# A change to a kernel

A Trainium2 kernel in Tile for eight cores. Each change is traced through the code before it is run; then its result is given, and at the end why.

## The inputs

From the reference program:

~~~python
kernel_name = 'mk_conv_preact_d2_conv_nchw16_c7ac28'
_drawn_inputs = setup_float32
def setup_float32(seed: int = 0):
    np.random.seed(seed)
    _w = jnp.asarray
    def _rec_inputs():
        import jax
        import jax.numpy as jnp
        _gk = jax.random.key(0)
        x = -0.000125 + 0.9999 * jax.random.normal(jax.random.fold_in(_gk, 1), (8, 16, 512, 512), jnp.float32)
        return x
    x = _rec_inputs()
    def _L0_conv_setup():
        import jax, jax.numpy as jnp
        import numpy as np
        from jax import lax
        K = 3
        P = 1
        _CONV_PAD = K - 1 - P
        def _rconv(a, w):
            return lax.conv_general_dilated(a, w, window_strides=(1, 1), padding=[(_CONV_PAD, _CONV_PAD), (_CONV_PAD, _CONV_PAD)], dimension_numbers=('NCHW', 'OIHW', 'NCHW'))
        key = jax.random.key(0)
        k1, k2, k3, k4, k5 = jax.random.split(key, 5)
        N, C_IN, C_OUT, H, W = (8, 16, 16, 512, 512)
        x = jax.random.normal(k1, (N, C_IN, H, W), dtype=jnp.float32)
        scale = 1.0 / np.sqrt(C_IN * K * K)
        w_real = jax.random.normal(k2, (C_IN, C_OUT, K, K), dtype=jnp.float32) * scale
        w_imag = jax.random.normal(k3, (C_IN, C_OUT, K, K), dtype=jnp.float32) * scale
        b_real = jax.random.normal(k4, (C_OUT,), dtype=jnp.float32) * scale
        b_imag = jax.random.normal(k5, (C_OUT,), dtype=jnp.float32) * scale
        return {'x': x, 'w_real': w_real, 'w_imag': w_imag, 'b_real': b_real, 'b_imag': b_imag}
    _L0_conv_all = _L0_conv_setup()
    _L0_conv_in = {k: v for k, v in _L0_conv_all.items() if k in ('w_real', 'w_imag', 'b_real', 'b_imag', )}
    del _L0_conv_all
    def _L1_conv_setup():
        import jax, jax.numpy as jnp
        import numpy as np
        from jax import lax
        KERNEL_SIZE = 15
        def _mean_filter(x, k):
            B, C, H, W = x.shape
            pad = k // 2
            kh = jnp.ones((1, 1, k, 1), x.dtype) / k
            kw = jnp.ones((1, 1, 1, k), x.dtype) / k
            xr = x.reshape(B * C, 1, H, W)
            y = lax.conv_general_dilated(xr, kh, (1, 1), [(pad, pad), (0, 0)])
            y = lax.conv_general_dilated(y, kw, (1, 1), [(0, 0), (pad, pad)])
            return y.reshape(B, C, H, W)
        key = jax.random.key(0)
        x = jax.random.normal(key, (8, 16, 512, 512), dtype=jnp.float32)
        return {'x': x}
    _L1_conv_all = _L1_conv_setup()
    _L1_conv_in = {k: v for k, v in _L1_conv_all.items() if k in ()}
    del _L1_conv_all
    return {
        "x": x,
        "L0_conv_w_real": _L0_conv_in["w_real"],
        "L0_conv_w_imag": _L0_conv_in["w_imag"],
        "L0_conv_b_real": _L0_conv_in["b_real"],
        "L0_conv_b_imag": _L0_conv_in["b_imag"],
    }
def setup_float32(seed=0):
    import zlib
    import numpy as np
    out = dict(_drawn_inputs(seed))
    spreads = {}
    factors = {'L0_conv_b_real': 200.0, 'L0_conv_b_imag': 200.0}
    for name, (base, spread) in spreads.items():
        noise = np.random.default_rng([zlib.crc32(name.encode()), seed]).standard_normal(out[name].shape)
        drawn = base * np.exp(spread * noise) if base else spread * noise
        out[name] = jnp.asarray(drawn.astype(out[name].dtype))
    for name, factor in factors.items():
        out[name] = (out[name] * factor).astype(out[name].dtype)
    return out
def setup_inputs():
    return {k: jnp.asarray(v).astype(jnp.bfloat16) for k, v in setup_float32(0).items()}
~~~

## The kernel

This version passes the check below.

~~~python
import ml_dtypes
import numpy as np
from concourse import bass, mybir
from concourse.libnrt import PhysicalAddress, get_dma_mask_from_physical, logical_to_physical_core_id
bf = mybir.dt.bfloat16
f32 = mybir.dt.float32
u16 = mybir.dt.uint16
ADD, SUB, MUL, POW = (mybir.AluOpType.add, mybir.AluOpType.subtract, mybir.AluOpType.mult, mybir.AluOpType.pow)
ACTF = mybir.ActivationFunctionType
IN_FLIGHT = 3
GROUPS = [list(range(8))]
H = 512
TH = 2 * np.pi / H
BOXR = 7
def tables():
    w = np.arange(256)
    kt = w.reshape(2, 128)
    Cf = np.zeros((128, 4, 2, 129))
    ve = 2 * np.arange(129)
    vo = 2 * np.arange(128) + 1
    for k in range(2):
        ang = TH * np.outer(kt[k], ve)
        Cf[:, k, 0, :] = np.cos(ang)
        Cf[:, k, 1, :] = -np.sin(ang)
        ang = TH * np.outer(kt[k], vo)
        Cf[:, 2 + k, 0, :128] = np.cos(ang)
        Cf[:, 2 + k, 1, :128] = -np.sin(ang)
    Cf[:, :, 1, 0][:, :2] = 0.0
    Cf[:, :2, 1, 128] = 0.0
    Ci = np.zeros((128, 2, 2, 256))
    a = np.arange(128)
    ang = TH * np.outer(2 * a, w)
    cw = np.where(a == 0, 1.0, 2.0)[:, None] / H
    Ci[:, 0, 0] = cw * np.cos(ang)
    Ci[:, 0, 1] = -2.0 / H * np.sin(ang)
    Ci[0, 0, 1] = ((-1.0) ** w) / H
    ang = TH * np.outer(2 * a + 1, w)
    Ci[:, 1, 0] = 2.0 / H * np.cos(ang)
    Ci[:, 1, 1] = -2.0 / H * np.sin(ang)
    ww = np.arange(H)
    Bf = (np.abs(ww[:, None] - ww[None, :]) <= BOXR).astype(float).reshape(4, 128, H)
    Bw = np.zeros((128, 4, 142))
    for k in range(4):
        lo, hi = max(0, 128 * k - 7), min(H, 128 * k + 135)
        Bw[:, k, :hi - lo] = Bf[k][:, lo:hi]
    Bh = np.zeros((128, 3, 128))
    for hin in range(121):
        for ho in range(114):
            Bh[hin, 0, ho] = abs(hin - ho) <= BOXR
    for hin in range(128):
        for ho in range(114):
            Bh[hin, 1, ho] = abs(hin - 7 - ho) <= BOXR
    for c in range(2):
        for hin in range(64):
            for ho in range(64):
                Bh[64 * c + hin, 2, 64 * c + ho] = abs(hin - ho) <= BOXR
    cs = np.zeros((8, 128, 2, 16))
    corr = np.zeros((8, 2, 2, 2, 16, 16, 2, 2, 16))
    Ms = np.zeros((8, 16, 8, 8, 3, 16))
    eye = np.eye(16)
    for r in range(8):
        for half in range(2):
            for g in range(16):
                for h2 in range(2):
                    th = TH * (64 * r + 32 * half + 2 * g + h2)
                    c, s = np.cos(th), np.sin(th)
                    for ri in range(2):
                        p0 = half * 64 + ri * 32 + h2 * 16
                        cs[r, p0:p0 + 16, 0, g] = c
                        cs[r, p0:p0 + 16, 1, g] = -s
                    for ro in range(2):
                        corr[r, half, 0, ro, :, g, ro, h2, :] = eye
                    corr[r, half, 1, 0, :, g, 0, h2, :] = c * eye
                    corr[r, half, 1, 1, :, g, 0, h2, :] = s * eye
                    corr[r, half, 1, 1, :, g, 1, h2, :] = c * eye
                    corr[r, half, 1, 0, :, g, 1, h2, :] = -s * eye
        for h8 in range(8):
            for t in range(8):
                th = TH * (64 * r + 8 * h8 + t)
                Ms[r, :, h8, t, 0, :] = eye
                Ms[r, :, h8, t, 1, :] = np.cos(th) * eye
                Ms[r, :, h8, t, 2, :] = np.sin(th) * eye
    p = np.arange(128)
    i = p % 16
    ri = (p // 32) % 2
    h2 = (p // 16) % 2
    mD = np.zeros((128, 2, 2))
    mO = np.zeros((128, 2, 2))
    mD[p, ri, h2] = 1.0
    mO[p, 1 - ri, h2] = np.where(ri == 0, 1.0, -1.0)
    I2 = np.zeros((128, 2, 2, 16))
    I2[p, ri, h2, i] = 1.0
    ind = (p[:, None] // 16 == i[None, :] // 2).astype(float)
    sel = np.zeros((8, 128, 128))
    for r in range(8):
        sel[r, 2 * r, :] = 1.0
    flag = np.zeros((8, 128, 1)); flag[0] = 1.0
    colm = np.zeros((128, 2))
    colm[:, 0] = 512.0 * (ri == 0)
    colm[:16, 1] = 512.0 * 512.0
    wcol = np.arange(H)
    cnt = np.minimum(wcol + BOXR, H - 1) - np.maximum(wcol - BOXR, 0) + 1
    edge = np.broadcast_to(15.0 - np.concatenate([cnt[:7], cnt[-7:]]), (128, 14))
    nCi = -Cf[:, :, 1, :]
    return dict(Cf=Cf.reshape(128, -1), Ci=Ci.reshape(128, -1), Bw=Bw.reshape(128, -1), Bh=Bh.reshape(128, -1),
                cs=cs.reshape(8, 128, 32), corr=corr.reshape(8, 128, 1024), Ms=Ms.reshape(8, 128, 384),
                mD=mD.reshape(128, 4), mO=mO.reshape(128, 4), I2=I2.reshape(128, 64), ind=ind, sel=sel, flag=flag,
                colm=colm, edge=edge, nCi=nCi.reshape(128, -1), eye=np.eye(128))
def input_shard_spec():
    return {"x": (None, None, ("core_a", "core_b", "hbm"), None)}
def kernel(tc, ins, outs):
    nc = tc.nc
    x, out = ins["x"], outs[0]
    wr_d, wi_d, br_d, bi_d = (ins["L0_conv_" + k] for k in ("w_real", "w_imag", "b_real", "b_imag"))
    NIMG = 8
    T = tables()
    def const_bf(key):
        return nc.inline_tensor(T[key].astype(ml_dtypes.bfloat16), name="tab_" + key)
    def const_f(key):
        return nc.inline_tensor(np.ascontiguousarray(T[key].astype(np.float32)), name="tab_" + key)
    pid = nc.sync.partition_id()
    recv = nc.dram_tensor("recv_out", [NIMG, 16, H, H], bf)
    from contextlib import ExitStack
    with ExitStack() as st:
        cp = st.enter_context(tc.sbuf_pool(name="consts", bufs=1))
        xp = st.enter_context(tc.sbuf_pool(name="xp", bufs=2))
        zp = st.enter_context(tc.sbuf_pool(name="zp", bufs=3))
        yp = st.enter_context(tc.sbuf_pool(name="yp", bufs=2))
        sp = st.enter_context(tc.sbuf_pool(name="sp", bufs=3))
        pbig = st.enter_context(tc.psum_pool(name="pbig", bufs=3))
        psml = st.enter_context(tc.psum_pool(name="psml", bufs=2))
        xns = {}
        def load_x(n):
            t_ = xp.tile([128, 8, H], bf, name="xn", bufs=3)
            nc.scalar.dma_start(out=t_[:].rearrange("p t w -> p (t w)"),
                                in_=x[n].rearrange("i h w -> (i h w)").rearrange("(p f) -> p f", p=128))
            xns[n] = t_
        load_x(0)
        def ld(key, shape, dt=bf, dyn=False):
            t_ = cp.tile(shape, dt, name="c_" + key)
            src = const_bf(key) if dt == bf else const_f(key)
            if dyn:
                nc.sync.dma_start(out=t_[:], in_=src[bass.ds(pid, 1)].rearrange("o p f -> (o p) f"))
            else:
                nc.sync.dma_start(out=t_[:], in_=src[:, :])
            return t_
        Ms = ld("Ms", [128, 384], dyn=True)
        eye = ld("eye", [128, 128])
        Cf = ld("Cf", [128, 4 * 2 * 129])
        wsr = cp.tile([128, 16, 9], bf, name="wsr")
        wsi = cp.tile([128, 16, 9], bf, name="wsi")
        for k in range(8):
            nc.sync.dma_start(out=wsr[16 * k:16 * k + 16], in_=wr_d.rearrange("i o a b -> i o (a b)"))
            nc.gpsimd.dma_start(out=wsi[16 * k:16 * k + 16], in_=wi_d.rearrange("i o a b -> i o (a b)"))
        cs = ld("cs", [128, 32], f32, dyn=True)
        mD = ld("mD", [128, 4], f32)
        mO = ld("mO", [128, 4], f32)
        ind = ld("ind", [128, 128], f32)
        colm = ld("colm", [128, 2], f32)
        I2 = ld("I2", [128, 64])
        nCi = ld("nCi", [128, 4 * 129])
        corr = ld("corr", [128, 1024], dyn=True)
        Ci = ld("Ci", [128, 1024])
        flag = ld("flag", [128, 1], f32, dyn=True)
        sel = ld("sel", [128, 128], f32, dyn=True)
        Bw = ld("Bw", [128, 4 * 142])
        Bh = ld("Bh", [128, 384])
        edge = ld("edge", [128, 14], f32)
        Cf4 = Cf[:].rearrange("p (k r v) -> p k r v", k=4, r=2)
        nCi3 = nCi[:].rearrange("p (k v) -> p k v", k=4)
        Ci4 = Ci[:].rearrange("p (a r w) -> p a r w", a=2, r=2)
        corr3 = corr[:].rearrange("p (g n) -> p g n", g=16)
        Bw3 = Bw[:].rearrange("p (k w) -> p k w", k=4)
        Bh3 = Bh[:].rearrange("p (v w) -> p v w", v=3)
        Ms3 = Ms[:].rearrange("p (t j) -> p t j", t=8)
        ones1 = cp.tile([128, 1], f32, name="ones1")
        nc.vector.memset(ones1[:], 1.0)
        ones128 = cp.tile([128, 128], f32, name="ones128")
        nc.vector.memset(ones128[:], 1.0)
        onerow = cp.tile([64, 128], bf, name="onerow")
        nc.vector.memset(onerow[:], 0.0)
        nc.vector.memset(onerow[0:1, :], 1.0)
        brow = cp.tile([64, 64], bf, name="brow")
        nc.vector.memset(brow[:], 0.0)
        nc.gpsimd.dma_start(out=brow[0:1, 0:16], in_=br_d[None, :])
        nc.gpsimd.dma_start(out=brow[0:1, 32:48], in_=bi_d[None, :])
        nc.vector.tensor_scalar(brow[:], brow[:], flag[0:64, 0:1], None, MUL)
        K = cp.tile([128, 16, 3, 64], bf, name="K")
        Wg = cp.tile([128, 3, 128], bf, name="Wg")
        def make_weights():
            comp = cp.tile([128, 6, 3, 16], f32, name="comp")
            for tap in range(3):
                def w_(s, ky):
                    return s[:, :, 3 * ky + 2 - tap]
                nc.vector.tensor_copy(comp[:, 0, tap, :], w_(wsr, 1))
                nc.vector.tensor_copy(comp[:, 1, tap, :], w_(wsi, 1))
                nc.vector.tensor_tensor(comp[:, 2, tap, :], w_(wsr, 0), w_(wsr, 2), ADD)
                nc.vector.tensor_tensor(comp[:, 3, tap, :], w_(wsi, 0), w_(wsi, 2), ADD)
                nc.vector.tensor_tensor(comp[:, 4, tap, :], w_(wsi, 2), w_(wsi, 0), SUB)
                nc.vector.tensor_tensor(comp[:, 5, tap, :], w_(wsr, 0), w_(wsr, 2), SUB)
            base = cp.tile([128, 3, 3, 4, 16], f32, name="wbase")
            tmpw = cp.tile([128, 12, 3, 16], f32, name="tmpw")
            for b in range(3):
                for n4 in range(4):
                    tw = tmpw[:, 4 * b + n4]
                    nc.vector.tensor_scalar(tw, comp[:, 2 * b + 1], mO[:, n4:n4 + 1], None, MUL)
                    nc.vector.scalar_tensor_tensor(base[:, b, :, n4, :], comp[:, 2 * b], mD[:, n4:n4 + 1], tw, MUL, ADD)
            basef = base[:].rearrange("p b t n o -> p b (t n o)")
            Kf = K[:].rearrange("p g t n -> p g (t n)")
            for g in range(16):
                tk = sp.tile([128, 192], f32, name="tk")
                nc.vector.scalar_tensor_tensor(tk[:], basef[:, 1], cs[:, g:g + 1], basef[:, 0], MUL, ADD)
                nc.vector.scalar_tensor_tensor(Kf[:, g], basef[:, 2], cs[:, 16 + g:17 + g], tk[:], MUL, ADD)
            nc.gpsimd.memset(Wg[:], 0.0)
            for c in range(4):
                j, ky = (1, 0) if c < 2 else (0, 2)
                rows = slice(32 * c, 32 * c + 16)
                for tap in range(3):
                    for ro in range(2):
                        if c % 2 == ro:
                            src, sg = wsr, -1.0 / 512
                        else:
                            src, sg = wsi, (1.0 if ro == 0 else -1.0) / 512
                        o0 = 32 * j + 16 * ro
                        nc.gpsimd.tensor_scalar(Wg[rows, tap, o0:o0 + 16], src[rows, :, 3 * ky + 2 - tap], sg, None, MUL)
            nc.gpsimd.tensor_copy(Wg[:, :, 64:128], Wg[:, :, 0:64])
        S = {}
        def evac(eng, out_, in_):
            if eng == "act":
                nc.scalar.copy(out_, in_)
            else:
                nc.vector.tensor_copy(out_, in_)
        def stage_a(n):
            xn = xns.pop(n)
            if n + 1 < NIMG:
                load_x(n + 1)
            pay = sp.tile([128, 196], u16, name="pay")
            payf = pay[:].bitcast(f32)
            junk = sp.tile([128, 8 * H], bf, name="junk", bufs=1)
            nc.scalar.activation(junk[:], xn[:].rearrange("p t w -> p (t w)"), ACTF.Square, accum_out=payf[:, 96:97])
            nc.vector.memset(payf[:, 97:98], 0.0)
            sd = xp.tile([128, 8, H], bf, name="sd", bufs=1)
            nc.vector.tensor_tensor(sd[:, :, 0:256], xn[:, :, 0:256], xn[:, :, 256:512], ADD)
            nc.vector.tensor_tensor(sd[:, :, 256:512], xn[:, :, 0:256], xn[:, :, 256:512], SUB)
            ps = psml.tile([128, 512], f32, name="sm")
            for k in range(4):
                for t in range(8):
                    nc.tensor.matmul(ps[:, 48 * k:48 * k + 48], lhsT=sd[:, t, 128 * k:128 * k + 128], rhs=Ms3[:, t, :],
                                     start=(t == 0), stop=(t == 7))
            nc.vector.tensor_copy(pay[:].bitcast(bf)[:, 0:192], ps[:, 0:192])
            r1 = sp.tile([128, 8, 196], u16, name="r1", bufs=2)
            with tc.collective(replica_groups=GROUPS, shared_outs=[r1[:]], sems=1, stream="st") as cc:
                inc = cc.remote_dma_broadcast_einops(r1[:], pay[:], remote_sem=cc.sems[0], repeat="R p f -> S p R f")
                cc.wait_inc(cc.sems[0], inc, acquire=[r1[:]])
            xT = xp.tile([128, 4, 1024], bf, name="xT", bufs=1)
            for tp in range(4):
                pt = psml.tile([128, 4, 256], bf, name="sm")
                for th in range(2):
                    for k in range(4):
                        nc.tensor.transpose(pt[:, k, 128 * th:128 * th + 128], sd[:, 2 * tp + th, 128 * k:128 * k + 128], eye[:])
                for th in range(2):
                    t = 2 * tp + th
                    nc.vector.tensor_copy(xT[:].rearrange("p k (h t i) -> p k h t i", h=8, t=8)[:, :, :, t, :],
                                          pt[:, :, 128 * th:128 * th + 128].rearrange("p k (i h) -> p k h i", i=16))
            Z = zp.tile([128, 16, 258], bf, name="Z", bufs=3)
            nc.gpsimd.memset(Z[:, :, 0:1], 0.0)
            for gp in range(8):
                pz = pbig.tile([128, 2, 512], f32, name="big")
                for gg in range(2):
                    g = 2 * gp + gg
                    for par in range(2):
                        c0, nn = (128, 129) if par == 0 else (0, 128)
                        for kk in range(2):
                            k = 2 * par + kk
                            for c in range(4):
                                half, ri = c // 2, c % 2
                                q0 = 32 * (half * 16 + g)
                                nc.tensor.matmul(pz[32 * c:32 * c + 32, gg, c0:c0 + nn], lhsT=xT[:, k, q0:q0 + 32],
                                                 rhs=Cf4[:, k, ri, 0:nn], start=(kk == 0), stop=(kk == 1),
                                                 tile_position=(0, 32 * c))
                evac("act", Z[:, 2 * gp:2 * gp + 2, 1:258], pz[:, :, 0:257])
            S[n] = dict(r1=r1, Z=Z)
        def stage_b(n):
            r1, Z = S[n]["r1"], S[n]["Z"]
            ss = sp.tile([128, 193], f32, name="ss", bufs=2)
            nc.vector.tensor_reduce(ss[:, 0:192], r1[:].bitcast(bf)[:, :, 0:192].rearrange("p r f -> p f r"), axis=mybir.AxisListType.X, op=ADD)
            nc.vector.tensor_reduce(ss[:, 192:193], r1[:].bitcast(f32)[:, :, 96:97].rearrange("p r f -> p f r"),
                                    axis=mybir.AxisListType.X, op=ADD)
            Sb = sp.tile([128, 4, 48], bf, name="Sb", bufs=2)
            nc.vector.tensor_copy(Sb[:], ss[:, 0:192])
            gsr = sp.tile([128, 8, 8, 2], f32, name="gsr", bufs=2)
            t16 = sp.tile([128, 8, 2], f32, name="t16", bufs=2)
            t8 = sp.tile([128, 8, 1], f32, name="t8", bufs=2)
            nc.vector.tensor_tensor(t16[:].rearrange("p a b -> p (a b)"), ss[:, 0:16], ss[:, 48:64], ADD)
            nc.vector.tensor_tensor(t8[:], t16[:, :, 0:1], t16[:, :, 1:2], ADD)
            nc.vector.tensor_copy(gsr[:], t8[:].unsqueeze(1).to_broadcast([128, 8, 8, 2]))
            pst = psml.tile([128, 512], f32, name="sm")
            nc.tensor.matmul(pst[:, 0:1], lhsT=gsr[:].rearrange("p a b c -> p (a b c)"), rhs=ones1[:], start=True, stop=True)
            nc.tensor.matmul(pst[:, 1:2], lhsT=ind[:], rhs=ss[:, 192:193], start=True, stop=True)
            v = sp.tile([128, 8], f32, name="v", bufs=3)
            nc.vector.tensor_scalar(v[:, 0:2], pst[:, 0:2], 1.0 / (2 * H * H), None, MUL)
            nc.vector.tensor_scalar(v[:, 2:3], v[:, 0:1], -1.0, None, MUL)
            nc.vector.scalar_tensor_tensor(v[:, 3:4], v[:, 0:1], v[:, 2:3], v[:, 1:2], MUL, ADD)
            nc.vector.tensor_scalar(v[:, 3:4], v[:, 3:4], 1e-5, None, ADD)
            nc.scalar.sqrt(v[:, 4:5], v[:, 3:4])
            nc.vector.reciprocal(v[:, 4:5], v[:, 4:5])
            rstd = v[:, 4:5]
            nc.vector.tensor_scalar(v[:, 5:7], colm[:], v[:, 0:1], None, MUL)
            nc.tensor.matmul(pst[:, 2:3], lhsT=sel[:], rhs=v[:, 0:1], start=True, stop=True)
            mg = sp.tile([128, 1], f32, name="mg", bufs=3)
            nc.vector.tensor_copy(mg[:], pst[:, 2:3])
            W = yp.tile([128, 16, 3, 64], bf, name="W", bufs=1)
            nc.vector.tensor_scalar(W[:].rearrange("p g t n -> p (g t n)"), K[:].rearrange("p g t n -> p (g t n)"), rstd, None, MUL)
            nc.vector.tensor_tensor(W[:, :, 1, :], W[:, :, 1, :], I2[:].unsqueeze(1).to_broadcast([128, 16, 64]), ADD)
            nc.vector.tensor_scalar(Z[:, :, 129:130], Z[:, :, 129:130], v[:, 5:6], None, SUB)
            pv = psml.tile([128, 512], f32, name="sm")
            nc.vector.memset(pv[:, 0:257], 0.0)
            for par in range(2):
                c0, nn = (128, 129) if par == 0 else (0, 128)
                for kk in range(2):
                    k = 2 * par + kk
                    a, z = (kk == 0), (kk == 1)
                    kw = dict(skip_group_check=True)
                    nc.tensor.matmul(pv[0:32, c0:c0 + nn], lhsT=Sb[:, k, 0:32], rhs=Cf4[:, k, 0, 0:nn], start=a, stop=z, tile_position=(0, 0), **kw)
                    nc.tensor.matmul(pv[32:64, c0:c0 + nn], lhsT=Sb[:, k, 0:32], rhs=Cf4[:, k, 1, 0:nn], start=a, stop=z, tile_position=(0, 32), **kw)
                    nc.tensor.matmul(pv[64:96, c0:c0 + nn], lhsT=Sb[:, k, 16:48], rhs=Cf4[:, k, 0, 0:nn], start=a, stop=False, tile_position=(0, 64), **kw)
                    nc.tensor.matmul(pv[96:128, c0:c0 + nn], lhsT=Sb[:, k, 16:48], rhs=Cf4[:, k, 1, 0:nn], start=a, stop=False, tile_position=(0, 96), **kw)
                    nc.tensor.matmul(pv[64:80, c0:c0 + nn], lhsT=Sb[:, k, 32:48], rhs=nCi3[:, k, 0:nn], start=False, stop=z, tile_position=(0, 64), **kw)
                    nc.tensor.matmul(pv[96:112, c0:c0 + nn], lhsT=Sb[:, k, 32:48], rhs=Cf4[:, k, 0, 0:nn], start=False, stop=z, tile_position=(0, 96), **kw)
            Sv = sp.tile([128, 258], bf, name="Sv", bufs=2)
            nc.vector.memset(Sv[:, 0:1], 0.0)
            nc.vector.tensor_scalar(Sv[:, 1:258], pv[:, 0:257], rstd, None, MUL)
            nc.vector.tensor_scalar(Sv[:, 129:130], pv[:, 128:129], v[:, 6:7], rstd, SUB, MUL)
            pg = psml.tile([128, 512], f32, name="sm")
            for vt, offs in ((0, (0, 129, 1)), (1, (129, 1, 130))):
                for tap in range(3):
                    nc.tensor.matmul(pg[:, 128 * vt:128 * vt + 128], lhsT=Wg[:, tap, :], rhs=Sv[:, offs[tap]:offs[tap] + 128],
                                     start=(tap == 0), stop=(tap == 2))
            nc.tensor.matmul(pg[:, 256:257], lhsT=Wg[:, 0, :], rhs=Sv[:, 128:129], start=True, stop=False)
            nc.tensor.matmul(pg[:, 256:257], lhsT=Wg[:, 1, :], rhs=Sv[:, 257:258], start=False, stop=True)
            G = sp.tile([128, 257], bf, name="G", bufs=2)
            nc.vector.tensor_copy(G[:], pg[:, 0:257])
            Y = yp.tile([128, 2, 16, 2, 64], bf, name="Y", bufs=1)
            for g4 in range(4):
                py = pbig.tile([128, 2, 512], f32, name="big")
                for gg in range(4):
                    g = 4 * g4 + gg
                    for vt, offs in ((0, (0, 129, 1)), (1, (129, 1, 130))):
                        o0 = gg * 128 + vt * 64
                        for tap in range(3):
                            for h in range(2):
                                r = slice(64 * h, 64 * h + 64)
                                nc.tensor.matmul(py[:, h, o0:o0 + 64], lhsT=Z[r, g, offs[tap]:offs[tap] + 128], rhs=W[r, g, tap, :],
                                                 start=(tap == 0), stop=False, tile_position=(64 * h, 0))
                        for h in range(2):
                            r = slice(64 * h, 64 * h + 64)
                            last = not (g == 0 and h == 0)
                            nc.tensor.matmul(py[:, h, o0:o0 + 64], lhsT=G[r, 128 * vt:128 * vt + 128], rhs=corr3[r, g, :],
                                             start=False, stop=last, tile_position=(64 * h, 0))
                            if not last:
                                nc.tensor.matmul(py[:, h, o0:o0 + 64], lhsT=onerow[:], rhs=brow[:], start=False, stop=True,
                                                 tile_position=(0, 0))
                evac("act", Y[:, :, 4 * g4:4 * g4 + 4].rearrange("p h g t n -> p h (g t n)"), py[:])
            pl = pbig.tile([128, 2, 512], f32, name="big")
            for g in range(16):
                o0 = 32 * g
                for h in range(2):
                    r = slice(64 * h, 64 * h + 64)
                    tp_ = (64 * h, 0)
                    last = not (g == 0 and h == 0)
                    nc.tensor.matmul(pl[0:1, h, o0:o0 + 32], lhsT=Z[r, g, 128:129], rhs=W[r, g, 0, 0:32], start=True, stop=False, tile_position=tp_)
                    nc.tensor.matmul(pl[0:1, h, o0:o0 + 32], lhsT=Z[r, g, 257:258], rhs=W[r, g, 1, 0:32], start=False, stop=False, tile_position=tp_)
                    nc.tensor.matmul(pl[0:1, h, o0:o0 + 32], lhsT=G[r, 256:257], rhs=corr3[r, g, 0:32], start=False, stop=last, tile_position=tp_)
                    if not last:
                        nc.tensor.matmul(pl[0:1, h, o0:o0 + 32], lhsT=onerow[:, 0:1], rhs=brow[:, 0:32], start=False, stop=True, tile_position=tp_)
            evac("act", Y[0:1, :, :, 0, 32:64], pl[0:1].rearrange("p h (g n) -> p h g n", g=16))
            X1 = yp.tile([128, 8, 4, 2, 64], bf, name="X1", bufs=2)
            for q in range(4):
                h, g0 = q // 2, 8 * (q % 2)
                pp = pbig.tile([128, 2, 512], f32, name="big")
                for wt in range(2):
                    for par in range(2):
                        for ri in range(2):
                            nc.tensor.matmul(pp[:, wt, 256 * par:256 * par + 256], lhsT=Ci4[:, par, ri, 128 * wt:128 * wt + 128],
                                             rhs=Y[:, h, g0:g0 + 8, par, 32 * ri:32 * ri + 32], start=(ri == 0), stop=(ri == 1))
                qs = sp.tile([128, 2, 256], bf, name="qs", bufs=2)
                evac("act", qs[:], pp[:, :, 256:512])
                for wt in range(2):
                    P_ = pp[:, wt, 0:256].rearrange("p (h c o) -> p c o h", h=16, c=8)
                    Q_ = qs[:, wt].rearrange("p (h c o) -> p c o h", h=16, c=8)
                    nc.vector.tensor_tensor(X1[:, :, wt, :, 16 * q:16 * q + 16], P_, Q_, ADD)
                    nc.vector.tensor_tensor(X1[:, :, 2 + wt, :, 16 * q:16 * q + 16], P_, Q_, SUB)
            r2 = yp.tile([128, 8, 512], bf, name="r2", bufs=2)
            with tc.collective(replica_groups=GROUPS, shared_outs=[r2[:]], sems=1, stream="a2a") as cc:
                inc = cc.remote_dma_broadcast_einops(r2[:], X1[:].rearrange("p c t o h -> p c (t o h)"), remote_sem=cc.sems[0],
                                                     rearrange="R p S f -> S p R f")
                cc.wait_inc(cc.sems[0], inc, acquire=[r2[:]])
            S[n] = dict(r2=r2, mg=mg)
        def stage_c(n):
            r2, mg = S[n]["r2"], S[n]["mg"]
            xr = xp.tile([128, 8, H], bf, name="xr", bufs=1)
            acc = sp.tile([128, 2], f32, name="acc", bufs=2)
            nc.vector.tensor_scalar(xr[:].rearrange("p k (r h) -> p k r h", r=8), r2[:].rearrange("p r (k h) -> p k r h", k=8),
                                    1.0, 0.0, MUL, ADD, accum_out=acc[:, 0:1])
            junk = sp.tile([128, 8 * H], bf, name="junk", bufs=1)
            nc.scalar.activation(junk[:], xr[:].rearrange("p k h -> p (k h)"), ACTF.Square, accum_out=acc[:, 1:2])
            pst = psml.tile([128, 512], f32, name="sm")
            nc.tensor.matmul(pst[:, 0:2], lhsT=ones128[:], rhs=acc[:], start=True, stop=True)
            v = sp.tile([128, 8], f32, name="v2", bufs=2)
            nc.vector.tensor_scalar(v[:, 0:2], pst[:, 0:2], 1.0 / (2 * H * H), None, MUL)
            nc.vector.tensor_scalar(v[:, 2:3], v[:, 0:1], -1.0, None, MUL)
            nc.vector.scalar_tensor_tensor(v[:, 3:4], v[:, 0:1], v[:, 2:3], v[:, 1:2], MUL, ADD)
            nc.vector.tensor_scalar(v[:, 3:4], v[:, 3:4], 1e-5, None, ADD)
            nc.scalar.sqrt(v[:, 4:5], v[:, 3:4])
            nc.vector.reciprocal(v[:, 4:5], v[:, 4:5])
            nc.vector.tensor_scalar(v[:, 5:6], v[:, 4:5], 1.0 / 225, None, MUL)
            nc.vector.tensor_scalar(v[:, 6:7], v[:, 5:6], v[:, 0:1], None, MUL)
            nc.vector.tensor_scalar(v[:, 7:8], v[:, 6:7], -15.0, None, MUL)
            ed = sp.tile([128, 14], f32, name="ed", bufs=2)
            nc.vector.tensor_scalar(ed[:], edge[:], v[:, 6:7], None, MUL)
            xk = xr[:].rearrange("p (t o) h -> p t o h", o=2)
            units = []
            for ch in range(2):
                for k in range(4):
                    lo = max(0, 114 * k - 7)
                    hi = 114 * k + 121
                    units.append(([(0, ch, lo, hi)], hi - lo, 114, 0 if k == 0 else 1, [(0, ch, 114 * k, 114 * k + 114)]))
            units.append(([(0, 0, 448, 512), (64, 1, 448, 512)], 128, 128, 2, [(0, 0, 448, 512), (64, 1, 448, 512)]))
            O = zp.tile([114, 8, H], bf, name="O", bufs=2)
            Ol = zp.tile([128, 1, H], bf, name="Ol", bufs=2)
            for u0 in range(0, 9, 2):
                us = units[u0:u0 + 2]
                px = pbig.tile([128, 2, 512], f32, name="big")
                xb = xp.tile([128, 2, H], bf, name="xb", bufs=3)
                for b, (lf, kk, m, var, rf) in enumerate(us):
                    for wt in range(4):
                        lo, hi = max(0, 128 * wt - 7), min(H, 128 * wt + 135)
                        cut = 128 * wt + 7 if wt else 0
                        for p0, ch, h0, h1 in lf:
                            rows, w_ = slice(p0, p0 + h1 - h0), xk[:, wt, ch, h0:h1]
                            if wt:
                                nc.tensor.matmul(px[rows, b, lo:cut], lhsT=w_, rhs=Bw3[:, wt, 0:cut - lo], start=False, stop=True,
                                                 skip_group_check=True)
                            nc.tensor.matmul(px[rows, b, cut:hi], lhsT=w_, rhs=Bw3[:, wt, cut - lo:hi - lo], start=True,
                                             stop=(wt == 3), skip_group_check=True)
                kmax = max(u[1] for u in us)
                if len({u[1] for u in us}) == 1:
                    parts = [(slice(0, len(us)), kmax)]
                else:
                    parts = [(slice(b, b + 1), u[1]) for b, u in enumerate(us)]
                for sl, kk in parts:
                    nc.scalar.activation(xb[0:kk, sl, :], px[0:kk, sl, :], ACTF.Identity, bias=v[0:kk, 7:8], scale=v[0:kk, 5:6])
                    nb = sl.stop - sl.start
                    for e0, c0 in ((0, 0), (7, H - 7)):
                        nc.gpsimd.tensor_tensor(xb[0:kk, sl, c0:c0 + 7], xb[0:kk, sl, c0:c0 + 7],
                                                ed[0:kk, e0:e0 + 7].unsqueeze(1).to_broadcast([kk, nb, 7]), ADD)
                po = pbig.tile([128, 2, 512], f32, name="big")
                for b, (lf, kk, m, var, rf) in enumerate(us):
                    nc.tensor.matmul(po[0:m, b, :], lhsT=Bh3[0:kk, var, 0:m], rhs=xb[0:kk, b, :], start=True, stop=False,
                                     skip_group_check=True)
                    for wt in range(4):
                        for p0, ch, h0, h1 in rf:
                            nc.tensor.matmul(po[p0:p0 + h1 - h0, b, 128 * wt:128 * wt + 128], lhsT=xk[:, wt, ch, h0:h1], rhs=eye[:],
                                             start=False, stop=(wt == 3), skip_group_check=True)
                if len(us) == 2:
                    nc.vector.tensor_scalar(O[:, u0:u0 + 2, :], po[0:114], mg[0:114, 0:1], None, ADD)
                else:
                    nc.vector.tensor_scalar(Ol[:, 0:1, :], po[:, 0:1], mg[:, 0:1], None, ADD)
            def main_rows(d, c0):
                return d[n, c0:c0 + 2, 0:456, :].rearrange("c (k p) w -> p c k w", p=114)
            O4 = O[:].rearrange("p (c k) w -> p c k w", c=2)
            with tc.collective(replica_groups=GROUPS, shared_outs=[recv[n]], sems=1, stream=f"out{n}") as cc:
                for arm in tc.SwitchCoreId([mybir.EngineType.Pool], n=128):
                    me = arm.logical % 8
                    base = arm.logical - me
                    phys = [logical_to_physical_core_id(base + r, arm.node_id_4, trn_type="TRN2") for r in range(8)]
                    if me == 0:
                        cc.wait_entry_barrier(synchronizes=[recv[n]])
                        cc.wait_inc(cc.sems[0], 3 * sum(bin(get_dma_mask_from_physical(q, phys[0])).count("1") for q in phys[1:]),
                                    acquire=[recv[n]])
                    else:
                        to = PhysicalAddress.from_phys(phys[0], node_id=arm.node_id_4)
                        kw = dict(remote_sem=cc.sems[0], pid=to.pnc, routing_id=to.rid,
                                  dma_engine_mask=get_dma_mask_from_physical(phys[me], phys[0]))
                        cc.remote_dma(main_rows(recv, 2 * me), O4, **kw)
                        for c in range(2):
                            cc.remote_dma(recv[n, 2 * me + c, 456:512, :], Ol[64 * c + 8:64 * c + 64, 0, :], **kw)
            with tc.If(pid == 0):
                sent = []
                def put(o_, i_):
                    d = nc.sync.dma_start(out=o_, in_=i_)
                    if len(sent) >= IN_FLIGHT:
                        tc.add_manual_dep(d.ins, sent[-IN_FLIGHT].ins.name,
                                          mybir.DependencyInfo(mybir.DependencyClass.Sync, mybir.DependencyReason.DATA),
                                          reason="few output stores in flight")
                    sent.append(d)
                for c in range(2):
                    put(out[n, c, 0:456, :].rearrange("(k p) w -> p k w", p=114), O4[:, c])
                    put(out[n, c, 456:512, :], Ol[64 * c + 8:64 * c + 64, 0, :])
                for c in range(2, 16):
                    put(out[n, c].rearrange("h w -> (h w)").rearrange("(p f) -> p f", p=128),
                        recv[n, c].rearrange("h w -> (h w)").rearrange("(p f) -> p f", p=128))
        stage_a(0)
        make_weights()
        stage_a(1)
        stage_b(0)
        for n in range(NIMG):
            if n + 2 < NIMG:
                stage_a(n + 2)
            if n + 1 < NIMG:
                stage_b(n + 1)
            stage_c(n)
~~~

## The check

Each version is built for the chip and then run in the instruction-level simulator with its race detector on. The run must end, and the outputs must be finite and agree with the reference within bounds. A version can fail by a data race, a semaphore race, a deadlock, NaN or inf, wrong values, a read of memory that it has not written, or a refusal by the build. The simulator fills memory that was never written with NaN and refuses most reads of bytes that still belong to an earlier tile. Tile gives a tile its slot at its first write; tiles of one tag take their slots in the order in which the code first writes them, while other ready work may be reordered; a deadlock over slots is found when the kernel is built.

## Change 1, to the kernel above

~~~diff
--- before.py
+++ after.py
@@ -56,7 +56,7 @@
                 Bh[64 * c + hin, 2, 64 * c + ho] = abs(hin - ho) <= BOXR
     cs = np.zeros((8, 128, 2, 16))
     corr = np.zeros((8, 2, 2, 2, 16, 16, 2, 2, 16))
-    Ms = np.zeros((8, 16, 8, 8, 3, 16))
+    Ms = np.zeros((8, 8, 16, 8, 3, 16))
     eye = np.eye(16)
     for r in range(8):
         for half in range(2):
@@ -76,10 +76,10 @@
                     corr[r, half, 1, 0, :, g, 1, h2, :] = -s * eye
         for h8 in range(8):
             for t in range(8):
-                th = TH * (64 * r + 8 * h8 + t)
-                Ms[r, :, h8, t, 0, :] = eye
-                Ms[r, :, h8, t, 1, :] = np.cos(th) * eye
-                Ms[r, :, h8, t, 2, :] = np.sin(th) * eye
+                th = TH * (64 * r + 8 * t + h8)
+                Ms[r, h8, :, t, 0, :] = eye
+                Ms[r, h8, :, t, 1, :] = np.cos(th) * eye
+                Ms[r, h8, :, t, 2, :] = np.sin(th) * eye
     p = np.arange(128)
     i = p % 16
     ri = (p // 32) % 2
@@ -90,7 +90,7 @@
     mO[p, 1 - ri, h2] = np.where(ri == 0, 1.0, -1.0)
     I2 = np.zeros((128, 2, 2, 16))
     I2[p, ri, h2, i] = 1.0
-    ind = (p[:, None] // 16 == i[None, :] // 2).astype(float)
+    ind = (i[:, None] // 2 == i[None, :] // 2).astype(float)
     sel = np.zeros((8, 128, 128))
     for r in range(8):
         sel[r, 2 * r, :] = 1.0
@@ -132,8 +132,9 @@
         xns = {}
         def load_x(n):
             t_ = xp.tile([128, 8, H], bf, name="xn", bufs=3)
-            nc.scalar.dma_start(out=t_[:].rearrange("p t w -> p (t w)"),
-                                in_=x[n].rearrange("i h w -> (i h w)").rearrange("(p f) -> p f", p=128))
+            for t in range(8):
+                eng = nc.sync if n == 0 and t % 2 else nc.scalar
+                eng.dma_start(out=t_[:, t, :], in_=x[n, :, 8 * t:8 * t + 8, :].rearrange("i h w -> h i w"))
             xns[n] = t_
         load_x(0)
         def ld(key, shape, dt=bf, dyn=False):
@@ -258,10 +259,7 @@
                 for th in range(2):
                     for k in range(4):
                         nc.tensor.transpose(pt[:, k, 128 * th:128 * th + 128], sd[:, 2 * tp + th, 128 * k:128 * k + 128], eye[:])
-                for th in range(2):
-                    t = 2 * tp + th
-                    nc.vector.tensor_copy(xT[:].rearrange("p k (h t i) -> p k h t i", h=8, t=8)[:, :, :, t, :],
-                                          pt[:, :, 128 * th:128 * th + 128].rearrange("p k (i h) -> p k h i", i=16))
+                evac("act" if tp % 2 else "dve", xT[:, :, 256 * tp:256 * tp + 256], pt[:])
             Z = zp.tile([128, 16, 258], bf, name="Z", bufs=3)
             nc.gpsimd.memset(Z[:, :, 0:1], 0.0)
             for gp in range(8):
@@ -278,7 +276,7 @@
                                 nc.tensor.matmul(pz[32 * c:32 * c + 32, gg, c0:c0 + nn], lhsT=xT[:, k, q0:q0 + 32],
                                                  rhs=Cf4[:, k, ri, 0:nn], start=(kk == 0), stop=(kk == 1),
                                                  tile_position=(0, 32 * c))
-                evac("act", Z[:, 2 * gp:2 * gp + 2, 1:258], pz[:, :, 0:257])
+                evac("act" if gp % 2 else "dve", Z[:, 2 * gp:2 * gp + 2, 1:258], pz[:, :, 0:257])
             S[n] = dict(r1=r1, Z=Z)
         def stage_b(n):
             r1, Z = S[n]["r1"], S[n]["Z"]
@@ -360,7 +358,7 @@
                             if not last:
                                 nc.tensor.matmul(py[:, h, o0:o0 + 64], lhsT=onerow[:], rhs=brow[:], start=False, stop=True,
                                                  tile_position=(0, 0))
-                evac("act", Y[:, :, 4 * g4:4 * g4 + 4].rearrange("p h g t n -> p h (g t n)"), py[:])
+                evac("act" if g4 % 2 else "dve", Y[:, :, 4 * g4:4 * g4 + 4].rearrange("p h g t n -> p h (g t n)"), py[:])
             pl = pbig.tile([128, 2, 512], f32, name="big")
             for g in range(16):
                 o0 = 32 * g
@@ -385,11 +383,10 @@
                                              rhs=Y[:, h, g0:g0 + 8, par, 32 * ri:32 * ri + 32], start=(ri == 0), stop=(ri == 1))
                 qs = sp.tile([128, 2, 256], bf, name="qs", bufs=2)
                 evac("act", qs[:], pp[:, :, 256:512])
-                for wt in range(2):
-                    P_ = pp[:, wt, 0:256].rearrange("p (h c o) -> p c o h", h=16, c=8)
-                    Q_ = qs[:, wt].rearrange("p (h c o) -> p c o h", h=16, c=8)
-                    nc.vector.tensor_tensor(X1[:, :, wt, :, 16 * q:16 * q + 16], P_, Q_, ADD)
-                    nc.vector.tensor_tensor(X1[:, :, 2 + wt, :, 16 * q:16 * q + 16], P_, Q_, SUB)
+                P_ = pp[:, :, 0:256].rearrange("p t (h c o) -> p c t o h", h=16, c=8)
+                Q_ = qs[:].rearrange("p t (h c o) -> p c t o h", h=16, c=8)
+                nc.vector.tensor_tensor(X1[:, :, 0:2, :, 16 * q:16 * q + 16], P_, Q_, ADD)
+                nc.vector.tensor_tensor(X1[:, :, 2:4, :, 16 * q:16 * q + 16], P_, Q_, SUB)
             r2 = yp.tile([128, 8, 512], bf, name="r2", bufs=2)
             with tc.collective(replica_groups=GROUPS, shared_outs=[r2[:]], sems=1, stream="a2a") as cc:
                 inc = cc.remote_dma_broadcast_einops(r2[:], X1[:].rearrange("p c t o h -> p c (t o h)"), remote_sem=cc.sems[0],
@@ -463,7 +460,10 @@
                             nc.tensor.matmul(po[p0:p0 + h1 - h0, b, 128 * wt:128 * wt + 128], lhsT=xk[:, wt, ch, h0:h1], rhs=eye[:],
                                              start=False, stop=(wt == 3), skip_group_check=True)
                 if len(us) == 2:
-                    nc.vector.tensor_scalar(O[:, u0:u0 + 2, :], po[0:114], mg[0:114, 0:1], None, ADD)
+                    if u0 % 4:
+                        nc.vector.tensor_scalar(O[:, u0:u0 + 2, :], po[0:114], mg[0:114, 0:1], None, ADD)
+                    else:
+                        nc.scalar.activation(O[:, u0:u0 + 2, :], po[0:114], ACTF.Identity, bias=mg[0:114, 0:1])
                 else:
                     nc.vector.tensor_scalar(Ol[:, 0:1, :], po[:, 0:1], mg[:, 0:1], None, ADD)
             def main_rows(d, c0):
~~~

### Trace

1. The hunks in order.
- `Ms` axes go from (core, 16, h8, t, 3, 16) to (core, h8, 16, t, 3, 16), and its angle from `8 * h8 + t` to `8 * t + h8`.
- `ind` rows go from `p // 16` to `i // 2`, with `i = p % 16`.
- `load_x`: one DMA becomes eight, into `t_[:, t, :]`; image 0 alternates scalar and sync queues. Tag `xn`, 3 slots, unchanged.
- `xT`: two permuting copies per `tp` become one straight copy, on ACT for odd `tp`. PSUM tag `sm`.
- `Z` evacuation: DVE for even `gp`. PSUM tag `big`.
- `Y` evacuation: DVE for even `g4`.
- `X1`: four `tensor_tensor` per `q` become two, over both `wt` at once.
- `O`: ACT for u0 = 0, 4; DVE for u0 = 2, 6. No collective or semaphore is touched.

2. Input layout. The local `x` has 64 rows per core: 16·64·512 / 128 = 4096 elements per partition. Formerly p = 8·channel + h8 held rows 8·h8 + t. The new source `x[n, :, 8 * t:8 * t + 8, :].rearrange("i h w -> h i w")` is [8, 16, 512], so p = 16·h + i and slot t holds row 8t + h. First t = 0 takes rows 0–7, t = 3 takes rows 24–31, t = 7 takes rows 56–63. Every row and all 128 partitions of all eight slots are written before `stage_a` reads `xn`.

3. Is this DMA legal? The destination is [128, 512] and the source [8, 16, 512], each 65,536 elements. The source's h step (512) and i step (64·512) cannot be merged. The destination takes partitions from dim 0 only, as required of SBUF. Outermost sizes 128 and 8 give k = 8 by the Trainium skill's rule in "DMA: Bandwidth & Descriptors", which compares the two sides' slowest dims and so permits different splits. Each run is 1024 bytes, far from the descriptor limit. Whether `dma_start` itself insists on equal shape tuples is not shown; that stays unknown and is not counted as a fault.

4. Do the tables follow the new layout? `Ms[r, h8, :, t, 0, :]` reshapes to partition 16·h8 + i and column 48t + 16·kind + j. Its angle uses row 64r + 8t + h8, which is the row in that slot: p = 37, t = 3 is h = 2, i = 5, row 26, and th uses 24 + 2. `Ms3[:, t, :]` still has 48 columns. The contraction sums over p, so `ps` keeps its meaning. The table agrees.

5. `ind`: the Square accumulator in `payf[:, 96:97]` is now per (h, channel) at p = 16h + i. The matmul needs rows whose channel pair equals the output's pair. Row 37 has i = 5, pair 2, and the new test gives 5 // 2 = 2. The other statistics, `gsr`, `sel`, `colm`, depend on channel columns and not on the input's partition order. The weights load to 16k + i separately. Nothing old remains.

6. `xT`: the transpose writes `pt[:, k, 128 * th + p]`. The straight copy places it at 256·tp + 128·th + 16h + i = 16·(8t + h) + i. The old view "(h t i)" placed it at 128·h8 + 16·t + i = 16·row + i. For row 26, channel 5: t = 3, tp = 1, th = 1, giving 256 + 128 + 32 + 5 = 421 = 16·26 + 5. Identical. `pt` is 4·256·2 = 2048 bytes, one bank, entirely written by the eight transposes. ACT may read bf16 from PSUM. The four `tp` trips fill columns 0–1023.

7. `Z` evacuation: `pz[:, :, 0:257]` is covered by even columns 128–256 and odd columns 0–127 on all four 32-partition blocks. Splitting engines by `gp` gives disjoint `Z` slices; the output has free dims [2, 257]. Tile tracks the copies against the matmuls and against later readers in `stage_b`. Could ACT and DVE collide on a bank? Separate live `big` tiles occupy separate banks, which closes it.

8. `Y` evacuation: DVE takes g4 = 0, 2, ACT takes 1, 3. Each `py` is two full banks, all 512 columns written per h. The later ACT overwrite of `Y[0:1, :, :, 0, 32:64]` overlaps all four copies, so the access history orders it behind the DVE ones.

9. `X1`. Values first: `P_ = pp[:, :, 0:256].rearrange("p t (h c o) -> p c t o h", h=16, c=8)` has shape [128, 8, 2, 2, 16]. `X1[:, :, 0:2, :, 16 * q:16 * q + 16]` has the same shape, and 2:4 likewise for the difference. q = 0, 1, 3 fill h columns 0–15, 16–31, 48–63. The arithmetic matches the old loop: t = wt and 2 + wt.

10. Does each operand fit the instruction? Besides partitions there are now four free dims (c, t, o, h).
- `P_`: steps 2, 512, 1, 16 with counts 8, 2, 2, 16. A pair merges when the outer step equals inner step × inner count: 2 against 1024, 512 against 2, 1 against 256. None merges, so four dims remain.
- `Q_`: steps 2, 256, 1, 16; 2 against 512, 256 against 2, 1 against 256. Four dims remain.
- Output: steps 512, 128, 64, 1; only t and o merge (128 = 64·2), leaving three.

So both inputs need four-dim patterns, beside a third operand, on VectorE.

11. Is four legal there? In "DVE: scalar operands, raw-bit mode" the Trainium skill names the two-tensor layout `s3s3d3_tt`, three 3-D patterns. Partitions are not among those dims: the SBUF page puts them in a single channel count. A size estimate agrees: with a 4-byte start and 16-bit steps and, presumably, 16-bit counts, a 3-D pattern takes 16 bytes and three take 48 of a 64-byte instruction. Three 4-D patterns would take 60, leaving four bytes for opcode, dtypes and semaphores. The removed loop gave at most three free dims (c, o, h) per operand.

12. Could the builder rescue it? A joint order h, c, t, o would need only three dims per operand (h and c merge in the inputs, t and o in the output), but the code requests c, t, o, h, and no printed line reorders or splits it. Other two-tensor operations stay at three or fewer: the new `W` add has [16, 64], `sd` has [8, 256], `xb` has [nb, 7]. The suspicion stands: the first `tensor_tensor` of `stage_b(0)` at q = 0 has an operand its encoding cannot hold.

13. `O`: u0 = 0 and 4 use Identity with bias `mg[0:114, 0:1]`, fp32 per partition, matching 114 partitions and two banks of `po`. This adds the same value as the DVE form. u0 = 2 and 6 stay on DVE, u0 = 8 writes `Ol`. All eight `O` units are written before the remote DMA, which closes it.

14. Ranking. The layout change is consistent through load, `Ms`, `ind` and `xT`, and the engine swaps are legal. The certain-looking fault is the four-free-dim `tensor_tensor` inputs in `X1`, independent of schedule and met while building. The unequal shape tuples of the load are a lesser doubt that would end the same way. The forecast is a build refusal; the remaining doubt is a builder that reorders or splits dims.

Verdict before the run: the build refuses it (chance of passing: 18 in 100).

### Result

The version passed the check.

## Why change 1 passed

A near version was refused by the build:

~~~text
AssertionError: tensor_tensor: in0 and in1 cannot both be in PSUM; an instruction reads at most one non-scalar input from PSUM (copy one to SBUF first)
~~~

From that version to this one:

~~~diff
--- before.py
+++ after.py
@@ -382,9 +382,10 @@
                             nc.tensor.matmul(pp[:, wt, 256 * par:256 * par + 256], lhsT=Ci4[:, par, ri, 128 * wt:128 * wt + 128],
                                              rhs=Y[:, h, g0:g0 + 8, par, 32 * ri:32 * ri + 32], start=(ri == 0), stop=(ri == 1))
-                for wt in range(2):
-                    P_ = pp[:, wt, 0:256].rearrange("p (h c o) -> p c o h", h=16, c=8)
-                    Q_ = pp[:, wt, 256:512].rearrange("p (h c o) -> p c o h", h=16, c=8)
-                    nc.vector.tensor_tensor(X1[:, :, wt, :, 16 * q:16 * q + 16], P_, Q_, ADD)
-                    nc.vector.tensor_tensor(X1[:, :, 2 + wt, :, 16 * q:16 * q + 16], P_, Q_, SUB)
+                qs = sp.tile([128, 2, 256], bf, name="qs", bufs=2)
+                evac("act", qs[:], pp[:, :, 256:512])
+                P_ = pp[:, :, 0:256].rearrange("p t (h c o) -> p c t o h", h=16, c=8)
+                Q_ = qs[:].rearrange("p t (h c o) -> p c t o h", h=16, c=8)
+                nc.vector.tensor_tensor(X1[:, :, 0:2, :, 16 * q:16 * q + 16], P_, Q_, ADD)
+                nc.vector.tensor_tensor(X1[:, :, 2:4, :, 16 * q:16 * q + 16], P_, Q_, SUB)
             r2 = yp.tile([128, 8, 512], bf, name="r2", bufs=2)
             with tc.collective(replica_groups=GROUPS, shared_outs=[r2[:]], sems=1, stream="a2a") as cc:
~~~

The place most easily broken is the widened add and subtract in `X1`. They read `P_` from `pp`, which is PSUM. The line that keeps them legal is `evac("act", qs[:], pp[:, :, 256:512])`: `Q_` is then a view of `qs`, an SBUF tile, so each `nc.vector.tensor_tensor` has one PSUM input. The near version took `Q_` from `pp[:, wt, 256:512]`, so both inputs were PSUM, and the build refused that with "in0 and in1 cannot both be in PSUM". The rule is in the message, and the Trainium skill's "PSUM" page agrees: given two PSUM tensor inputs, VectorE reads the second as zeros without an error. On a chip the near version would therefore likely lose the odd part (not run).

The values hold too. `P_`, `Q_` and the `X1` slices all have shape [128, 8, 2, 2, 16] in the order c, t, o, h. The new row order agrees through `load_x`, `Ms` and `ind`, and slot 256·tp + 128·th + 16h + i of `xT` equals 16·row + i. The run shows the build took the four free dims; by what route it does not show.

The trace in hindsight. Steps 11 and 12 went wrong. The dim counts of step 10 recount correctly for the order c, t, o, h, but step 11 took "three 3-D patterns" of `s3s3d3_tt` as the limit on what this call may request. That page names the layout only to say it has no immediate. The SBUF page describes an operand's `step_elem`/`num_elem` pairs as a 4-D layout, which the step passed over. Step 12 itself found an equivalent order h, c, t, o with three dims per operand, so a valid three-dim form existed; it then treated a lack of printed reordering as refusal. Step 12 also calls the `W` add new, although no hunk of change 1 touches it. Step 14's "certain-looking fault" rested on that unknown builder behaviour.

No step asked how many inputs of the new `tensor_tensor` lie in PSUM. The unchanged `evac("act", qs[:], ...)` answers it: one. Step 3's doubt about unequal shape tuples in the load did not materialise; the passing version contains that load and was built. The layout steps 2, 4, 5 and 6 stand.

To carry over. When VectorE two-input operations on matmul results are merged or rewritten, check first that at most one tensor input is in PSUM. Do not forecast a refusal from a named instruction layout alone when an equivalent dim order fits it.
